# A change to a kernel

A Trainium2 kernel in raw Bass. Each change is traced through the code before it is run; then its result is given, and at the end why.

## The inputs

From the reference program:

~~~python
kernel_name = 'mk_perceiver_d2_seqx_r8_659c73'
~~~

The reference program's inputs, by name, type and shape:

~~~text
x: float32 [128, 32, 128]
ctx_1024: float32 [128, 257, 128]
L0_xattn_qkv_w: float32 [384, 128]
L0_xattn_kv_y_w: float32 [256, 128]
L0_xattn_proj_w: float32 [128, 128]
L0_xattn_proj_b: float32 [128]
L0_xattn_q_norm_w: float32 [8]
L0_xattn_k_norm_w: float32 [8]
L0_attn_Wq: float32 [128, 128]
L0_attn_bq: float32 [128]
L0_attn_Wk: float32 [128, 128]
L0_attn_bk: float32 [128]
L0_attn_Wv: float32 [128, 128]
L0_attn_bv: float32 [128]
L0_attn_Wp: float32 [128, 128]
L0_attn_bp: float32 [128]
L0_attn_lambda_q1: float32 [8, 1, 8]
L0_attn_lambda_k1: float32 [8, 1, 8]
L0_attn_lambda_q2: float32 [8, 1, 8]
L0_attn_lambda_k2: float32 [8, 1, 8]
L0_ffn_gate_w: float32 [64, 128]
L0_ffn_w_gate: float32 [64, 96, 128]
L0_ffn_w_up: float32 [64, 96, 128]
L0_ffn_w_down: float32 [64, 128, 96]
L1_xattn_W_qa: float32 [8, 128, 128]
L1_xattn_b_qa: float32 [8, 128]
L1_xattn_W_ka: float32 [8, 128, 128]
L1_xattn_b_ka: float32 [8, 128]
L1_xattn_W_va: float32 [8, 128, 128]
L1_xattn_b_va: float32 [8, 128]
L1_xattn_W_qt: float32 [8, 128, 128]
L1_xattn_b_qt: float32 [8, 128]
L1_xattn_W_kt: float32 [8, 128, 128]
L1_xattn_b_kt: float32 [8, 128]
L1_xattn_W_vt: float32 [8, 128, 128]
L1_xattn_b_vt: float32 [8, 128]
L1_xattn_W_o: float32 [8, 128, 128]
L1_xattn_b_o: float32 [8, 128]
L1_xattn_W_ffn: float32 [8, 128, 128]
L1_xattn_b_ffn: float32 [8, 128]
L1_xattn_gamma: float32 [8, 128]
L1_xattn_beta: float32 [8, 128]
L1_xattn_gating_factor: float32 [8]
L1_attn_Wq: float32 [128, 128]
L1_attn_bq: float32 [128]
L1_attn_Wk: float32 [128, 128]
L1_attn_bk: float32 [128]
L1_attn_Wv: float32 [128, 128]
L1_attn_bv: float32 [128]
L1_attn_Wo: float32 [128, 128]
L1_attn_bo: float32 [128]
L1_ffn_ln1_g: float32 [128]
L1_ffn_ln1_b: float32 [128]
L1_ffn_w_qkv: float32 [128, 384]
L1_ffn_b_qkv: float32 [384]
L1_ffn_w_o: float32 [128, 128]
L1_ffn_b_o: float32 [128]
L1_ffn_ln2_g: float32 [128]
L1_ffn_ln2_b: float32 [128]
L1_ffn_gate_w: float32 [128, 8]
L1_ffn_gate_b: float32 [8]
L1_ffn_W1: float32 [8, 128, 512]
L1_ffn_b1: float32 [8, 512]
L1_ffn_W2: float32 [8, 512, 128]
L1_ffn_b2: float32 [8, 128]
~~~

## The kernel

This version passes the check below. Parts that the changes do not touch are left out, as marked.

~~~python
import concourse.bass as bass
from concourse import mybir
from contextlib import ExitStack
from concourse.alu_op_type import AluOpType as ALU
FP32 = mybir.dt.float32
FP32R = mybir.dt.float32r
ACT = mybir.ActivationFunctionType
AX = mybir.AxisListType
P = 128
B, N, D = 128, 32, 128
M = 257
BT = P // N
TILES = B // BT
# ... lines 14 to 17 left out
SQUARES = ["x_q", "x_k", "x_v", "c_k", "c_v", "x_o",
# ... lines 19 to 21 left out
           "m_q", "m_k", "m_v", "m_o"]
COLS = ["x_qn", "x_kn", "a_bq", "a_bk",
        "y_bqa", "y_bqas", "y_bqt", "y_bqts", "y_bka", "y_bkas", "y_bkt", "y_bkts", "y_gamma", "y_beta",
# ... lines 25 to 31 stand in the diff
        if k == name:
            return at, w
        at += w
    raise KeyError(name)
def load_four(nc, eng, row, at, top):
    return nc.values_load_multi_w_load_instructions(row[:, at:at + 4], engines=(eng,), min_val=0, max_val=top,
                                                     skip_runtime_bounds_check_because="the table is clamped when it is made")[1]
class Signal:
    def __init__(self, sem, per=1, first=0):
        self.sem, self.per, self.first = sem, per, first
    def upto(self, tile, n=None):
        return tile * self.per + (self.per if n is None else n) + self.first
    def given(self, tile, n=None):
        value = self.upto(tile, n)
        return not isinstance(value, int) or value > 0
def bc(ap, shape):
    return ap.broadcast_to(list(shape))
def copy(pool, out, in_, one):
    for _ in in_.shape[2:]:
        one = one.unsqueeze(1)
    return pool.tensor_tensor(out, in_, bc(one, in_.shape), ALU.mult)
def signals(nc, prefix, names):
    out = {}
    for item in names.split():
        name, *more = item.split(":")
        out[name] = Signal(nc.alloc_semaphore(name=f"{prefix}_{name}"), *map(int, more))
    return out
def release(nc, *groups):
    nc.clear_and_free_semaphores([signal.sem for group in groups for signal in group])
    nc.all_engine_barrier()
# ... lines 62 to 70 left out
    act.activation(dst, log, ACT.Exp, scale=-0.5).then_inc(done.sem, 1)
def moments(dve, S, buf, slots, i, src, n="", after=None, each=True):
# ... lines 73 to 83 left out
    for s, t in slots:
        ins = dve.bn_aggr(mean[:, s, :], stats[:, s, :])
    ins.then_inc(S["mean" + n].sem, 1)
def normalize(dve, S, buf, slots, i, src, dst, n=""):
    _, mean, rstd = buf
# ... lines 89 to 92 left out
def self_attention(nc, sh, prefix, cfg):
    x, W, cols, rows = sh["x"], sh["W"], sh["cols"], sh["rows"]
# ... lines 95 to 100 left out
    GW = HG * (HD + 1)
# ... lines 102 to 108 left out
    S = signals(nc, prefix, "stats mean log rstd normed stats2 mean2 log2 rstd2 normed2 xT_turned xT qk_made q k "
                "kbd q_zeroed v_made vbd scored maxed shifted p inv p_turned pT mixed scaled biased o "
                "o_turned oT projected with_bias done:1:4")
    r = cfg.get("route")
    if r:
        R = signals(nc, prefix + "r", "stats mean log rstd normed turned xT logits_made logits top cut marked shifted exped "
                    "masked ranked based val found slots carry carried kept total part den inv weighted same scaled "
                    f"share ready gate_in:{16 if r.first else 32} own_bias")
        E, TOP, RK = r.E, r.TOP, P + r.E
    with ExitStack() as ctx:
        def sb(name, *shape):
            return ctx.enter_context(nc.sbuf_tensor(f"{prefix}_{name}", [P, SLOTS, *shape], FP32))
# ... lines 121 to 131 left out
        if r:
            def rb(name, *shape):
                return ctx.enter_context(nc.sbuf_tensor(f"{prefix}r_{name}", [P, SLOTS, *shape], FP32))
# ... lines 135 to 144 left out
        ps = ctx.enter_context(nc.psum_tensor(f"{prefix}_ps", [P, SLOTS, 2, WIDE], FP32))
        block = ctx.enter_context(nc.Block())
# ... lines 147 to 150 left out
        def run(eng, start, step, finish):
# ... lines 152 to 166 left out
            def _(sp):
                sp.dma_start(r.gate_w[:, :], r.gate_w_from).then_inc(R["gate_in"].sem, 16)
                if not r.first:
                    sp.dma_start(r.gate_b[:, :], r.gate_b_from.partition_broadcast(P)).then_inc(R["gate_in"].sem, 16)
# ... lines 171 to 212 left out
            def values(slots):
                for s, t in slots:
                    for b in range(BT):
                        for h in range(HG):
                            mm = pe.matmul(ps[h * N:(h + 1) * N, s, 0, b * D:(b + 1) * D],
                                           xT[:, s, b * N:(b + 1) * N], w("v"), start=True, stop=True)
                    mm.then_inc(S["v_made"].sem, 1)
# ... lines 220 to 428 left out
        def _(dve):
# ... lines 430 to 436 left out
            acc = sh["acc"]
# ... lines 438 to 449 left out
            def values(slots):
                for s, t in slots:
                    dve.wait_ge(S["v_made"].sem, S["v_made"].upto(t))
                    v = ps[:, s, 0, :].rearrange("p (b h d) -> p b h d", b=BT, h=H)
                    dve.tensor_tensor(vbd[:, s, :, :, 0:HD], v, bc(quad.unsqueeze(1).unsqueeze(3), (P, BT, H, HD)),
                                      ALU.mult).then_inc(S["vbd"].sem, 1)
# ... lines 456 to 460 left out
            def shift(slots):
# ... lines 462 to 500 left out
            def route_select(j):
                slots, mine, tiles = pair_of(j)
                dve.wait_ge(R["logits_made"].sem, R["logits_made"].upto(slots[-1][1]))
                for s, t in slots:
                    if r.first:
                        ins = dve.tensor_copy(logits[:, s, :], ps[:, s, 0, P:P + E])
                    else:
                        ins = dve.tensor_tensor(logits[:, s, :], ps[:, s, 0, P:P + E], r.gate_b[:, :], ALU.add)
# ... lines 509 to 514 left out
                    dve.memset(top[:, mine, TOP:8], LOWEST).then_inc(R["cut"].sem, 1)
                    dve.wait_ge(R["cut"].sem, R["cut"].upto(j))
                for s, t in slots:
                    ins = dve.match_replace(marked[:, s, :], top[:, s, :], logits[:, s, :], LOWEST)
# ... lines 519 to 524 left out
            def route_base(j):
                slots, mine, tiles = pair_of(j)
                dve.wait_ge(R["ranked"].sem, R["ranked"].upto(slots[-1][1]))
                for s, t in slots:
                    ins = dve.tensor_tensor(r.bases[:, t, :], ps[:, s, 0, RK:RK + E], sh["region"][:, 0:E], ALU.add)
                ins.then_inc(R["based"].sem, 1)
            def route_rest(j):
# ... lines 532 to 538 left out
                for s, t in slots:
                    ins = dve.max(top8[:, s, :], val[:, s, :])
                ins.then_inc(R["found"].sem, 1)
                dve.wait_ge(R["found"].sem, R["found"].upto(j))
                dve.tensor_scalar(r.idx[:, tiles, :], top8[:, mine, :], -1.0, None, ALU.add).then_inc(R["slots"].sem, 1)
# ... lines 544 to 571 left out
                dve.tensor_reduce(r.share[:, tiles, :].unsqueeze(3), scaled[:, :, :, :], AX.X, ALU.add)\
                    .then_inc(R["share"].sem, 1)
                dve.wait_ge(R["share"].sem, R["share"].upto(j))
            def residual(slots):
                for s, t in slots:
                    dve.wait_ge(S["with_bias"].sem, S["with_bias"].upto(t))
                    dve.tensor_tensor(res[:, t, :], res[:, t, :], y1[:, s, :], ALU.add).then_inc(S["done"].sem, 1)
# ... lines 579 to 584 stand in the diff
                        dve.wait_ge(R["gate_in"].sem, R["gate_in"].upto(0))
                first, second = slots_of(0, 0), slots_of(1, 1)
                measure(0, first)
                norm(0, first)
                measure(1, second)
                values(first)
# ... lines 591 to 635 left out
def differential_weight(nc, dve, sh, lam):
    step = Signal(nc.alloc_semaphore(name="lambda_step"))
# ... lines 638 to 656 left out
def cross_attention_one(nc, sh, d):
    x, W, cols, rows = sh["x"], sh["W"], sh["cols"], sh["rows"]
    ident, quad, pick, batch, same8 = sh["ident"], sh["quad"], sh["pick"], sh["batch"], sh["same8"]
# ... lines 660 to 662 left out
    KEYS = M + N
    UN = 2 * BT
    GW = HG * HD
# ... lines 666 to 669 left out
    S = signals(nc, "x", f"k_made:{BT} k_squared:{BT} kss:{BT} k_log:{BT} k_root:{BT} k:{BT} v_made:{BT} v:{BT} "
                f"kx_in:{BT} scored:{UN} maxed:{UN} exped:{UN} kept:{UN} turned:{UN} pT:{UN} mixed:{UN} "
                "stats mean log rstd normed xT_turned xT qk_made qk_squared qk_kept qkss qk_log qk_root qn kn "
                "q_wide own_made vx vl px_turned pxT mixed_all inv maskinv last_scaled spread masked summed "
                "o_made o_parts oT projected with_bias done")
    ctx_in = [Signal(nc.alloc_semaphore(name=f"x_ctx_in{s}"), 16) for s in range(2)]
    with ExitStack() as ctx:
        def sb(name, *shape):
            return ctx.enter_context(nc.sbuf_tensor(f"x_{name}", [P, *shape], FP32))
# ... lines 679 to 698 left out
        block = ctx.enter_context(nc.Block())
        def run(eng, tile, start, finish):
# ... lines 701 to 710 left out
        def _(sp):
            def load(t, s):
                if S["v_made"].given(t - 2):
                    sp.wait_ge(S["v_made"].sem, S["v_made"].upto(t - 2))
                sp.dma_start(ctxT[:, s, :, :], d["ctx"][:, bass.ds(t * BT, BT), :]).then_inc(ctx_in[s].sem, 16)
            load(0, 0)
            load(1, 1)
            sh["load_later"](sp)
            with sp.Fori(1, TILES // 2) as i:
                load(i * 2, 0)
                load(i * 2 + 1, 1)
            sp.wait_ge(sh["later"].sem, sh["later"].upto(0))
# ... lines 723 to 725 left out
        def _(pe):
            def scores(t, s, u):
# ... lines 728 to 734 left out
                for g in range(2):
                    gg = 2 * p + g
# ... lines 737 to 790 left out
            def values(t, s, j):
                pe.wait_ge(S["k_log"].sem, S["k_log"].upto(t, j + 1))
                for c in range(MC):
                    mm = pe.matmul(ps_y[:, c * D:(c + 1) * D], ctxT[:, s, j, c * P:(c + 1) * P], w("c_v"),
                                   start=True, stop=True)
                mm.then_inc(S["v_made"].sem, 1)
# ... lines 797 to 1024 left out
                copy(pool, kT[:, j % 2, M:KEYS], kn[:, s, j * N:(j + 1) * N], sh["one"]).then_inc(S["kx_in"].sem, 1)
# ... lines 1026 to 1034 left out
                copy(pool, pl[:, s, 2 * p:2 * p + 2, b:b + 1], prob[:, p, :, ML:M], sh["one"]).then_inc(S["kept"].sem, 1)
# ... lines 1036 to 1050 left out
            def tile(t, s, prev=True, nxt=True):
                n = 1 - s
                own_keys(t, s, 1)
                keep(t, s, 0)
                keep(t, s, 1)
                own_keys(t, s, 2)
                keep(t, s, 2)
                keep(t, s, 3)
                own_keys(t, s, 3)
                keep(t, s, 4)
                if nxt:
                    widen(t + 1, n)
                keep(t, s, 5)
                if nxt:
                    own_keys(t + 1, n, 0)
                keep(t, s, 6)
                if prev:
                    add(t - 1)
                keep(t, s, 7)
# ... lines 1070 to 1233 left out
    x, W, cols, rows = sh["x"], sh["W"], sh["cols"], sh["rows"]
    ident, quad, pick, acc = sh["ident"], sh["quad"], sh["pick"], sh["acc"]
# ... lines 1236 to 1244 left out
    S = signals(nc, "y", f"ka_made:{BT} kt_made:{BT} ka_parts:{BT} kt_parts:{BT} ka:{BT} kt:{BT} v_made:{BT} v:{BT} "
                f"scored:{UN} maxed:{UN} exped:{UN} kept:{UN} turned:{UN} pT:{UN} mixed:{UN} "
                "stats mean log rstd normed z_kept xT_turned xT q_made q_parts qa qt wide_a wide_t last_made "
                "vl_biased vl pl_turned plT mixed_all inv maskinv masked o_made oT projected with_bias done "
                "last_zeroed last_kept row_masks:3 w_rounded ctx_rounded:4 ctx_split:4 rope_in gate_in gate_exped gate:4 "
                "weighed summed gathered")
    rows_in = [Signal(nc.alloc_semaphore(name=f"y_rows_in{s}"), 16 * TOP1) for s in range(2)]
    ctx_in = [Signal(nc.alloc_semaphore(name=f"y_ctx_in{s}"), 16) for s in range(2)]
    with ExitStack() as ctx:
        def sb(name, *shape, p=P, dt=FP32):
            return ctx.enter_context(nc.sbuf_tensor(f"y_{name}", [p, *shape], dt))
# ... lines 1256 to 1271 left out
        last, vlb, vl = sb("last", 2, KB), sb("vlb", D, p=KB), sb("vl", 2, BT, D, p=KB)
# ... lines 1273 to 1278 left out
        picked, weighed, summed = sb("picked", 2, TOP1 * D), sb("weighed", TOP1, D), sb("summed", D)
        idy, w8, ys = sh["idy"], sh["w8"], d["ys"]
# ... lines 1281 to 1285 left out
        block = ctx.enter_context(nc.Block())
# ... lines 1287 to 1297 left out
        def _(sp):
            def load(t, s):
                if S["v_made"].given(t - 2):
                    sp.wait_ge(S["v_made"].sem, S["v_made"].upto(t - 2))
                sp.dma_start(ctxT[:, s, :, :], d["ctx"][:, bass.ds(t * BT, BT), :]).then_inc(ctx_in[s].sem, 16)
            sp.dma_start(rope[:, :, :], d["rope"]).then_inc(S["rope_in"].sem, 16)
            sp.dma_start(gate[:, 0:1], d["gating"].partition_broadcast(P)).then_inc(S["gate_in"].sem, 16)
            load(0, 0)
            load(1, 1)
            with sp.Fori(1, TILES // 2) as i:
                load(i * 2, 0)
                load(i * 2 + 1, 1)
        def w_parts(first, last=None):
# ... lines 1311 to 1383 left out
            def values(t, s, j):
                pe.wait_ge(S["kt_parts"].sem, S["kt_parts"].upto(t, j + 1))
                for c in range(MC):
                    mm = products(pe, ps_x[:, c * 2 * D:(c + 1) * 2 * D], ctx_parts(s, j, c * P, (c + 1) * P),
                                  w_parts("y_va", "y_vt"))
                mm.then_inc(S["v_made"].sem, 1)
# ... lines 1390 to 1595 left out
                copy(pool, pl[:, s, p, :, b:b + 1], prob[:, p, :, ML:M], sh["one"]).then_inc(S["kept"].sem, 1)
# ... lines 1597 to 1635 left out
                copy(pool, acc[:, bass.ds(t, 1), :], xn[:, :].unsqueeze(1), sh["one"]).then_inc(S["z_kept"].sem, 1)
# ... lines 1637 to 1644 left out
                copy(pool, w_hi[:, :, :], W[:, SPLIT:SPLIT + NW, :], sh["one"]).then_inc(S["w_rounded"].sem, 1)
# ... lines 1646 to 1878 left out
def feed_forward(nc, sh):
    x, acc, W, cols, rows = sh["x"], sh["acc"], sh["W"], sh["cols"], sh["rows"]
    g, b = COLS.index("y_gamma"), COLS.index("y_beta")
    S = signals(nc, "z", "stats mean log rstd normed turned xT made biased relued done:1:8")
    with ExitStack() as ctx:
        def sb(name, *shape):
            return ctx.enter_context(nc.sbuf_tensor(f"z_{name}", [P, MANY, *shape], FP32))
        stats, mean, rstd, logv = sb("stats", 6), sb("mean", 2), sb("rstd", 1), sb("logv", 1)
        xn, xT, y1, y2 = sb("xn", D), sb("xT", D), sb("y1", D), sb("y2", D)
        ps = ctx.enter_context(nc.psum_tensor("z_ps", [P, MANY, WIDE], FP32))
        block = ctx.enter_context(nc.Block())
        @block.tensor
        def _(pe):
            with pe.Fori(0, TILES // MANY) as i:
                slots = [(s, i * MANY + s) for s in range(MANY)]
                for s, t in slots:
                    pe.wait_ge(S["normed"].sem, S["normed"].upto(t))
                    pe.transpose(ps[:, s, 0:P], xn[:, s, :], sh["ident"]).then_inc(S["turned"].sem, 1)
                for s, t in slots:
                    pe.wait_ge(S["xT"].sem, S["xT"].upto(t))
                    pe.matmul(ps[:, s, P:2 * P], xT[:, s, :], W[:, SQUARES.index("y_f"), :], start=True, stop=True)\
                        .then_inc(S["made"].sem, 1)
        @block.scalar
        def _(act):
            with act.Fori(0, TILES // MANY) as i:
                slots = [(s, i * MANY + s) for s in range(MANY)]
                inverse_root(act, S["mean"], S["log"], S["rstd"], i, mean[:, :, 1:2], logv[:, :, :],
                             rstd[:, :, :], 1.0, sh["eps_ln"])
                for s, t in slots:
                    act.wait_ge(S["turned"].sem, S["turned"].upto(t))
                    act.activation(xT[:, s, :], ps[:, s, 0:P], ACT.Identity, bias=cols[:, b:b + 1],
                                   scale=cols[:, g:g + 1]).then_inc(S["xT"].sem, 1)
                for s, t in slots:
                    act.wait_ge(S["biased"].sem, S["biased"].upto(t))
                    act.activation(y2[:, s, :], y1[:, s, :], ACT.Relu).then_inc(S["relued"].sem, 1)
        @block.gpsimd
        def _(pool):
            with pool.Fori(0, TILES // MANY) as i:
                for s in range(MANY):
                    t = i * MANY + s
                    pool.wait_ge(S["relued"].sem, S["relued"].upto(t))
                    pool.tensor_tensor(x[:, bass.ds(t, 1), :], x[:, bass.ds(t, 1), :], y2[:, s:s + 1, :], ALU.add)\
                        .then_inc(S["done"].sem, 1)
        @block.vector
        def _(dve):
            dve.sem_inc(S["done"].sem, MANY)
            with dve.Fori(0, TILES // MANY) as i:
                slots = [(s, i * MANY + s) for s in range(MANY)]
                moments(dve, S, (stats, mean, rstd), slots, i, lambda s, t: acc[:, t, :])
                normalize(dve, S, (stats, mean, rstd), slots, i, lambda s, t: acc[:, t, :], lambda s, t: xn[:, s, :])
                for s, t in slots:
                    dve.wait_ge(S["made"].sem, S["made"].upto(t))
                    dve.tensor_tensor(y1[:, s, :], ps[:, s, P:2 * P], rows[:, ROWS.index("y_bf"), :], ALU.add)\
                        .then_inc(S["biased"].sem, 1)
    release(nc, S.values())
E1, F1, TOP1 = 64, 96, 8
E2, F2, TOP2 = 8, 512, 2
GROUP = 4
GROUPS = TILES // GROUP
LOWEST = -3e38
REGION = B * N + P
BLOCK = P
BLOCKS, BLOCKS2 = 320, 72
PAIRS = BLOCKS // 2
STARTS = B * N // BLOCK
RING = 8
class Routing:
    def __init__(self, nc, ctx, sh, d, prefix, E, TOP, BLOCKS, LATE, xs, normed, gate_w, gate_b, share=None, idy=None, scale=None, bias=None):
        def sb(name, *shape, dt=FP32, p=P):
            return ctx.enter_context(nc.sbuf_tensor(f"{prefix}_{name}", [p, *shape], dt))
        BF = mybir.dt.bfloat16
        self.prefix, self.E, self.TOP, self.BLOCKS, self.LATE, self.xs = prefix, E, TOP, BLOCKS, LATE, xs
        self.first, self.scale, self.bias = scale is None, scale, bias
        self.gate_w_from, self.gate_b_from = gate_w, gate_b
        self.gate_w, self.gate_b = sb("gate_w", E), sb("gate_b", E)
        self.normed = sb("rows", TILES, D) if normed is None else normed
        self.idx = sb("idx", TILES, 8, dt=mybir.dt.uint32)
        self.idy = sb("idy", TILES, 8, dt=mybir.dt.uint32) if idy is None else idy
        self.share = sb("share", TILES, TOP) if share is None else share
        self.masks, self.bases = sb("masks", TILES, E, dt=BF), sb("bases", TILES, E)
        self.carry, self.carry_bf = sb("carry", E), sb("carry_bf", E, dt=BF)
# ... lines 1960 to 1966 stand in the diff
def place_blocks(nc, sh, r, load):
# ... lines 1968 to 1973 stand in the diff
            return ctx.enter_context(nc.sbuf_tensor(f"{prefix}_{name}", [p, *shape], dt))
        BF = mybir.dt.bfloat16
        cnt, cmp, nb, nb_bf = sb("cnt", 1, p=E), sb("cmp", STARTS, p=E), sb("nb", 1, p=E), sb("nb_bf", P, dt=BF, p=E)
        shift, vals, tops = sb("shift", E), sb("vals", TILES, E), sb("tops", TILES, 8)
        last, ind = sb("last", 1, p=E), sb("ind", BLOCKS, dt=BF, p=E)
        line = sb("line", 4, BLOCKS, p=1)
        tails, zeros = sb("tails", E, dt=mybir.dt.int32, p=1), sb("zeros", D)
        ps = ctx.enter_context(nc.psum_tensor(f"{prefix}_ps", [P, MANY, WIDE], FP32))
        block = ctx.enter_context(nc.Block())
        @block.tensor
        def _(pe):
            pe.matmul(ps[0:E, 0, 0:1], r.carry_bf[:, :], r.ones[:, 0:1], start=True, stop=True)
            pe.matmul(ps[0:1, 4, 0:E], r.ones[:, 0:1], r.carry_bf[:, :], start=True, stop=True)\
                .then_inc(S["counted"].sem, 1)
            pe.wait_ge(S["blocks"].sem, S["blocks"].upto(0))
            pe.matmul(ps[0:E, 1, 0:1], r.upper[0:E, 0:E], nb_bf[:, 0:1], start=True, stop=True)
            pe.matmul(ps[:, 5, 0:E], nb_bf[:, :], r.upper[0:E, 0:E], start=True, stop=True).then_inc(S["first"].sem, 1)
            pe.wait_ge(S["ends"].sem, S["ends"].upto(0))
            pe.matmul(ps[0:1, 2, 0:BLOCKS], r.ones[0:E, 0:1], ind[:, :], start=True, stop=True)
            pe.matmul(ps[0:1, 3, 0:BLOCKS], nb_bf[:, 0:1], ind[:, :], start=True, stop=True).then_inc(S["started"].sem, 1)
        @block.sync
        def _(sp):
            load(sp)
            sp.wait_ge(S["zeros"].sem, S["zeros"].upto(0))
            sp.wait_ge(S["tails"].sem, S["tails"].upto(0))
# ... lines 1999 to 2004 stand in the diff
            pool.memset(zeros[:, :], 0.0).then_inc(S["zeros"].sem, 1)
# ... lines 2006 to 2011 stand in the diff
            dve.scalar_tensor_tensor(tails[:, :], ps[0:1, 4, 0:E], -1.0, sh["region"][0:1, 0:E], ALU.add, ALU.add)\
                .then_inc(S["tails"].sem, 1)
# ... lines 2014 to 2019 left out
            dve.tensor_copy(nb_bf[:, :], bc(nb[:, :], (E, P))).then_inc(S["blocks"].sem, 1)
            dve.wait_ge(S["first"].sem, S["first"].upto(0))
            dve.tensor_tensor(last[:, :], ps[0:E, 1, 0:1], nb[:, :], ALU.add).then_inc(step.sem, 1)
            dve.wait_ge(step.sem, step.upto(2))
            dve.tensor_scalar(ind[:, :], sh["blocks"][0:E, 0:BLOCKS], last[:, 0:1], None, ALU.is_ge).then_inc(S["ends"].sem, 1)
            dve.wait_ge(S["started"].sem, S["started"].upto(0))
            dve.tensor_scalar(line[:, 0, :], ps[0:1, 2, 0:BLOCKS], float(REGION), None, ALU.mult)
            dve.tensor_scalar(line[:, 1, :], ps[0:1, 2, 0:BLOCKS], float(E - 1), None, ALU.min)
            dve.tensor_scalar(line[:, 2, :], ps[0:1, 2, 0:BLOCKS], float(E), None, ALU.is_lt)
            dve.tensor_tensor(line[:, 3, :], sh["blocks"][0:1, 0:BLOCKS], ps[0:1, 3, 0:BLOCKS], ALU.subtract).then_inc(step.sem, 1)
            dve.wait_ge(step.sem, step.upto(3))
# ... lines 2031 to 2053 stand in the diff
            return ctx.enter_context(nc.sbuf_tensor(f"f_{name}", [p, *shape], dt))
        x, ident = sh["x"], sh["ident"]
        weights, tab = sb("weights", E1, 2 * F1 + D), r.tab
        xs, ys = d["xs"], d["ys"]
        held = Signal(nc.alloc_semaphore(name="f_weights_in"), 16)
        place_blocks(nc, sh, r, lambda sp: sp.dma_start(weights[:, :, :], d["w_one"]).then_inc(held.sem, 16))
        S = signals(nc, "fe", "xT_turned xT up_made silu hid h_turned hT down_made y_kept")
        x_in = [Signal(nc.alloc_semaphore(name=f"fe_x_in{s}"), 32) for s in range(RING)]
        y_out = [Signal(nc.alloc_semaphore(name=f"fe_y_out{s}"), 16) for s in range(RING)]
        with ExitStack() as inner:
            def sbi(name, *shape):
                return inner.enter_context(nc.sbuf_tensor(f"fe_{name}", [P, *shape], FP32))
            xg, yk = sbi("xg", RING, 2, D), sbi("yk", RING, 2, D)
# ... lines 2067 to 2076 left out
            def _(sp):
                at = {}
                def load(j):
                    s = j % RING
                    if j >= RING:
                        sp.wait_ge(S["xT_turned"].sem, S["xT_turned"].upto(j - RING))
# ... lines 2083 to 2085 left out
                    for c in range(2):
                        sp.dma_start(xg[:, s, c, :], xs[bass.ds(at[j][c], BLOCK), :]).then_inc(x_in[s].sem, 16)
# ... lines 2088 to 2124 left out
                        pe.wait_ge(S["y_kept"].sem, S["y_kept"].upto(j - 2))
# ... lines 2126 to 2142 left out
            def _(act):
# ... lines 2144 to 2156 left out
                def store(j):
                    s = j % RING
                    act.wait_ge(S["y_kept"].sem, S["y_kept"].upto(j))
                    act.dma_start(ys[j * 2 * BLOCK:(j + 1) * 2 * BLOCK, :].rearrange("(c p) d -> p c d", p=P),
                                  yk[:, s, :, :]).then_inc(y_out[s].sem, 16)
# ... lines 2162 to 2169 left out
                for s in range(RING):
                    act.wait_ge(y_out[s].sem, y_out[s].upto(PAIRS // RING - 1))
                act.preload_act_table_set("natural_log_exp_and_others")
            @block.vector
            def _(dve):
# ... lines 2175 to 2187 left out
                def keep_y(j):
                    b, s = j % 2, j % RING
                    dve.wait_ge(S["down_made"].sem, S["down_made"].upto(j))
                    if j >= RING:
                        dve.wait_ge(y_out[s].sem, y_out[s].upto(j // RING - 1))
                    dve.tensor_copy(yk[:, s, :, :], halves(ps_y, b, D)).then_inc(S["y_kept"].sem, 1)
# ... lines 2194 to 2198 left out
                    if j >= 0:
                        keep_y(j)
        release(nc, S.values(), x_in, y_out, [held])
# ... lines 2202 to 2212 stand in the diff
            sp.dma_start(w1[:, :, :], d["w1"]).then_inc(held.sem, 16)
            sp.dma_start(w2[:, :, :, :], d["w2"]).then_inc(held.sem, 16)
            sp.dma_start(b1[:, :, :], d["b1"].partition_broadcast(P)).then_inc(held.sem, 16)
            sp.dma_start(b2[:, :, :], d["b2"].partition_broadcast(P)).then_inc(held.sem, 16)
# ... lines 2217 to 2227 stand in the diff
            block = inner.enter_context(nc.Block())
            @block.sync
            def _(sp):
                for j in range(BLOCKS2):
                    s = j % RING
# ... lines 2233 to 2240 stand in the diff
                def find(j):
                    expert[j // 4] = load_four(nc, mybir.EngineType.PE, tab[0:1, 1, :], j, E2 - 1)
                def turn_x(j):
                    b, s = j % 2, j % RING
                    pe.wait_ge(x_in[s].sem, x_in[s].upto(j // RING))
# ... lines 2246 to 2263 left out
                def down(j):
                    b = j % 2
                    pe.wait_ge(S["hid"].sem, S["hid"].upto(j))
                    if j >= 2:
                        pe.wait_ge(S["y_kept"].sem, S["y_kept"].upto(j - 2))
# ... lines 2269 to 2272 left out
                pe.wait_ge(held.sem, held.upto(0))
# ... lines 2274 to 2285 left out
            def _(act):
                g, b_ = COLS.index("m_g2"), COLS.index("m_b2")
                def keep_xT(j):
# ... lines 2289 to 2292 left out
                    act.activation(xT[:, b, :], ps_x[:, b, 0:P], ACT.Identity, bias=cols[:, b_:b_ + 1],
                                   scale=cols[:, g:g + 1]).then_inc(S["xT"].sem, 1)
                def relu(j):
                    b = j % 2
                    act.wait_ge(S["h_turned"].sem, S["h_turned"].upto(j))
                    if j >= 2:
# ... lines 2299 to 2321 stand in the diff
                def keep_up(j):
                    b = j % 2
                    if j % 4 == 0:
                        expert[j // 4] = load_four(nc, mybir.EngineType.DVE, tab[0:1, 1, :], j, E2 - 1)
# ... lines 2326 to 2331 left out
                def keep_y(j):
                    b, s = j % 2, j % RING
                    dve.wait_ge(S["down_made"].sem, S["down_made"].upto(j))
                    if j >= RING:
                        dve.wait_ge(y_out[s].sem, y_out[s].upto(j // RING - 1))
                    dve.tensor_tensor(yk[:, s:s + 1, :], ps_y[:, b:b + 1, 0:D], b2[:, bass.ds(expert[j // 4][j % 4], 1), :], ALU.add)\
                        .then_inc(S["y_kept"].sem, 1)
                dve.wait_ge(held.sem, held.upto(0))
                for j in range(-2, BLOCKS2):
                    if j + 2 < BLOCKS2:
# ... lines 2342 to 2382 stand in the diff
B_CFG = dict(q="b_q", k="b_k", v="b_v", o="b_o", bq="b_bq", bk="b_bk", bv="b_bv", bo="b_bo")
M_CFG = dict(q="m_q", k="m_k", v="m_v", o="m_o", bq="m_bq", bk="m_bk", bv="m_bv", bo="m_bo",
             norm_g="m_g1", norm_b="m_b1", twice=True)
def perceiver(nc, d, out, phases="xafybme"):
    with ExitStack() as ctx:
        def sb(name, shape):
            return ctx.enter_context(nc.sbuf_tensor(name, shape, FP32))
        sh = {}
        x = sb("x", [P, TILES, D])
        W = sb("W", [P, len(SQUARES), D])
        cols = sb("cols", [P, len(COLS)])
        rows = sb("rows", [P, len(ROWS), D])
        consts = sb("consts", [P, sum(CONSTS.values())])
        lam_in, lam_prod, lam_sum = sb("lam_in", [P, 256]), sb("lam_prod", [P, 128]), sb("lam_sum", [P, 32])
        sh.update(x=x, W=W, cols=cols, rows=rows, lam_in=lam_in[:, :], lam_prod=lam_prod[:, :],
                  lam_sum=lam_sum[:, :], acc=sb("acc", [P, TILES, D]), w8=sb("w8", [P, TILES, TOP1]),
                  idy=ctx.enter_context(nc.sbuf_tensor("idy", [P, TILES, TOP1], mybir.dt.uint32)))
        sh["lambda_capped"] = Signal(nc.alloc_semaphore(name="lambda_capped"))
        sh["lambda_exped"] = Signal(nc.alloc_semaphore(name="lambda_exped"))
        for k in CONSTS:
            at, n = const_offset(k)
# ... lines 2404 to 2406 left out
        loaded = nc.alloc_semaphore(name="loaded")
        first = SQUARES.index("x_o") + 1
        later = Signal(nc.alloc_semaphore(name="later_loaded"), 48)
        def load_later(sp):
            sp.dma_start(W[:, first:, :], d["squares"][:, first:, :]).then_inc(later.sem, 16)
            sp.dma_start(rows[:, 1:, :], d["rows"][1:, :].partition_broadcast(P)).then_inc(later.sem, 16)
            sp.dma_start(lam_in[:, :], d["lam"].partition_broadcast(P)).then_inc(later.sem, 16)
        sh.update(load_later=load_later, later=later)
        with nc.Block() as block:
            @block.sync
            def _(sp):
                sp.dma_start(x[:, :, :], d["x"].rearrange("(t p) d -> p t d", p=P)).then_inc(loaded, 16)
                sp.dma_start(W[:, 0:first, :], d["squares"][:, 0:first, :]).then_inc(loaded, 16)
                sp.dma_start(cols[:, :], d["cols"]).then_inc(loaded, 16)
                sp.dma_start(consts[:, :], d["consts"]).then_inc(loaded, 16)
                sp.dma_start(rows[:, 0:1, :], d["rows"][0:1, :].partition_broadcast(P)).then_inc(loaded, 16)
                sp.wait_ge(loaded, 80)
            @block.vector
            def _(dve):
                dve.memset(eps[:, 0:1], LN_EPS)
                dve.memset(eps[:, 1:2], RMS_EPS)
            @block.scalar
            def _(act):
                act.preload_act_table_set("natural_log_exp_and_others")
        if "x" in phases:
            cross_attention_one(nc, sh, d)
        with ExitStack() as routed:
            r = Routing(nc, routed, sh, d, "f", E1, TOP1, BLOCKS, 3, d["xs"], sh["acc"], d["gate_one"], None,
                        share=sh["w8"], idy=sh["idy"])
# ... lines 2436 to 2442 left out
        with ExitStack() as routed:
            g, b = COLS.index("m_g2"), COLS.index("m_b2")
            r = Routing(nc, routed, sh, d, "g", E2, TOP2, BLOCKS2, 1, d["xs2"], None, d["gate_two"], d["gate_b"],
                        scale=cols[:, g:g + 1], bias=cols[:, b:b + 1])
# ... lines 2447 to 2450 left out
def _constants():
    import numpy as np
    p = np.arange(P)
    c = {
# ... lines 2455 to 2461 left out
        "own4s": (p[:, None] // 8 % 4 == np.arange(4)[None, :]) * 8.0 ** -0.5,
        "quad": p[:, None] // N == np.arange(16)[None, :] % 4,
        "pick": p[:, None] % N == np.arange(N)[None, :],
        "one": np.ones((P, 1)),
        "upper": p[:, None] < p[None, :],
        "region": np.tile(np.arange(E1) * REGION + 1, (P, 1)),
# ... lines 2468 to 2473 stand in the diff
    inv = 1.0 / 10000.0 ** (np.arange(0, hd, 2, dtype=np.float32) / np.float32(hd))
    angle = np.arange(M, dtype=np.float32)[None, :] * inv.astype(np.float32)[p % hd % 8][:, None]
    sign = np.where(p % 2 == 0, -1.0, 1.0)[:, None]
    rope = np.stack([np.cos(angle), np.sin(angle) * sign], axis=1).astype(np.float32)
    return np.concatenate([c[k].astype(np.float32) for k in CONSTS], axis=1), rope
def _layout(i):
# ... lines 2480 to 2522 left out
    return {k: np.ascontiguousarray(v) for k, v in a.items()}
def kernel(**inputs):
    import concourse.bacc as _bacc
    from concourse.bass_utils import run_bass_kernel_spmd as _run
    nc = _bacc.Bacc("TRN2", target_bir_lowering=False, num_devices=1)
    arrays = _layout(inputs)
# ... lines 2529 to 2536 stand in the diff
    r = _run(nc, [{k + "_dram": v for k, v in arrays.items()}], core_ids=[0])
    return r.results[0]["out"].reshape(B, N, D)
~~~

## The check

Each version is built for the chip and then run in the instruction-level simulator with its race detector on. The run must end, and the outputs must be finite and agree with the reference within bounds. A version can fail by a data race, a semaphore race, a deadlock, NaN or inf, wrong values, a read of memory that it has not written, or a refusal by the build. The simulator fills memory that was never written with NaN and refuses most reads of bytes that still belong to an earlier tile.

## Change 1, to the kernel above

~~~diff
--- before.py
+++ after.py
@@ -25,7 +25,8 @@
         "b_bq", "b_bk", "m_bq", "m_bk", "m_g1", "m_b1", "m_g2", "m_b2"]
 ROWS = ["x_bo", "a_bv", "a_bo", "y_bva", "y_bvt", "y_bo", "y_bf", "b_bv", "b_bo", "m_bv", "m_bo"]
 CONSTS = {"ident": 128, "same8": 128, "head8": 16, "head16": 8, "head8s": 16, "head16q": 4, "quad": 16, "own4": 4, "own4s": 4,
-          "pick": 32, "batch": 4, "iota": 8, "one": 1, "upper": 128, "region": 64, "starts": 32, "blocks": 320}
+          "pick": 32, "batch": 4, "iota": 8, "one": 1, "upper": 128, "region": 64, "starts": 32, "blocks": 320,
+          "dest": 64, "dump": 1}
 def const_offset(name):
     at = 0
     for k, w in CONSTS.items():
@@ -579,6 +580,9 @@
             def start():
                 if r:
                     dve.tensor_copy(r.upper[:, :], sh["upper"])
+                    if not r.first:
+                        dve.tensor_copy(r.dest[:, :, :].rearrange("p t k -> p (t k)"), sh["dest"])
+                        dve.tensor_copy(r.dump[:, :], sh["dump"])
                     dve.memset(r.ones[:, :], 1.0).then_inc(R["ready"].sem, 1)
                     dve.tensor_scalar(own_bias[:, :], own4, col("bk"), None, ALU.mult).then_inc(R["own_bias"].sem, 1)
                     if not r.first:
@@ -1960,7 +1964,16 @@
         self.upper, self.ones = sb("upper", P, dt=BF), sb("ones", P, dt=BF)
         self.tab = sb("tab", 2, BLOCKS, dt=mybir.dt.int32, p=1)
         self.scattered = Signal(nc.alloc_semaphore(name=f"{prefix}_scattered"), 16)
+        self.named = None if self.first else Signal(nc.alloc_semaphore(name=f"{prefix}_named"), 16)
+        if not self.first:
+            self.xs_to = d["xs2_to"]
+            self.dest = sb("dest", TILES, TOP, dt=mybir.dt.uint32)
+            self.dump = sb("dump", 1, dt=mybir.dt.uint32)
     def scatter(self, pool, t):
+        if not self.first:
+            for k in range(self.TOP):
+                pool.indirect_dma_start(out=self.xs_to, out_offset=bass.IndirectOffsetOnAxis(ap=self.idx[:, t, k:k + 1], axis=0),
+                                        in_=self.dest[:, t, k:k + 1], in_offset=None).then_inc(self.named.sem, 16)
         for k in range(self.TOP):
             pool.indirect_dma_start(out=self.xs, out_offset=bass.IndirectOffsetOnAxis(ap=self.idx[:, t, k:k + 1], axis=0),
                                     in_=self.normed[:, t, :], in_offset=None).then_inc(self.scattered.sem, 16)
@@ -1968,6 +1981,7 @@
     prefix, E, TOP, BLOCKS, xs, tab, idy = r.prefix, r.E, r.TOP, r.BLOCKS, r.xs, r.tab, r.idy
     S = signals(nc, prefix, "zeros tails counted cmp blocks first ends started table")
     zeroed = Signal(nc.alloc_semaphore(name=f"{prefix}_zeroed"), 16)
+    dumped = Signal(nc.alloc_semaphore(name=f"{prefix}_dumped"), 16)
     step = Signal(nc.alloc_semaphore(name=f"{prefix}_step"))
     with ExitStack() as ctx:
         def sb(name, *shape, dt=FP32, p=P):
@@ -1999,6 +2013,12 @@
             for e in range(E):
                 at = sp.value_load(tails[0:1, e:e + 1], min_val=e * REGION, max_val=e * REGION + B * N)
                 sp.dma_start(xs[bass.ds(at, BLOCK), :], zeros[:, :]).then_inc(zeroed.sem, 16)
+                if not r.first:
+                    sp.dma_start(r.xs_to[bass.ds(at, BLOCK), :], r.dump[:, :]).then_inc(dumped.sem, 16)
+            if not r.first:
+                sp.dma_start(xs[E * REGION:E * REGION + BLOCK, :], zeros[:, :]).then_inc(dumped.sem, 16)
+                sp.dma_start(r.xs_to[E * REGION:E * REGION + BLOCK, :], r.dump[:, :]).then_inc(dumped.sem, 16)
+                sp.wait_ge(dumped.sem, dumped.upto(E + 1))
             sp.wait_ge(zeroed.sem, zeroed.upto(E - 1))
         @block.gpsimd
         def _(pool):
@@ -2006,6 +2026,8 @@
             for t in range(TILES - 2 * r.LATE, TILES):
                 r.scatter(pool, t)
             pool.wait_ge(r.scattered.sem, r.scattered.upto(TILES * TOP - 1))
+            if not r.first:
+                pool.wait_ge(r.named.sem, r.named.upto(TILES * TOP - 1))
         @block.vector
         def _(dve):
             dve.wait_ge(S["counted"].sem, S["counted"].upto(0))
@@ -2031,23 +2053,28 @@
             dve.scalar_tensor_tensor(line[:, 0, :], line[:, 3, :], float(BLOCK), line[:, 0, :], ALU.mult, ALU.add)\
                 .then_inc(step.sem, 1)
             dve.wait_ge(step.sem, step.upto(4))
-            dve.tensor_tensor(tab[:, 0, :], line[:, 0, :], line[:, 2, :], ALU.mult)
-            dve.tensor_copy(tab[:, 1, :], line[:, 1, :])
-            dve.scalar_tensor_tensor(shift[:, :], ps[:, 5, 0:E], float(BLOCK), sh["region"][:, 0:E], ALU.mult, ALU.subtract)\
-                .then_inc(step.sem, 1)
-            dve.wait_ge(step.sem, step.upto(5))
-            dve.tensor_tensor(vals[:, :, :], r.bases[:, :, :], bc(shift[:, :].unsqueeze(1), (P, TILES, E)), ALU.add)\
-                .then_inc(step.sem, 1)
-            dve.wait_ge(step.sem, step.upto(6))
-            dve.tensor_tensor(vals[:, :, :], vals[:, :, :], r.masks[:, :, :], ALU.mult).then_inc(step.sem, 1)
-            dve.wait_ge(step.sem, step.upto(7))
-            for t in range(TILES):
-                ins = dve.max(tops[:, t, :], vals[:, t, :])
-            ins.then_inc(step.sem, 1)
-            dve.wait_ge(step.sem, step.upto(8))
-            dve.tensor_copy(idy[:, :, :], tops[:, :, :]).then_inc(S["table"].sem, 1)
-            dve.wait_ge(S["table"].sem, S["table"].upto(0))
-    release(nc, S.values(), [r.scattered, zeroed, step])
+            if not r.first:
+                dve.tensor_scalar(tab[:, 0, :], line[:, 0, :], float(E * REGION), None, ALU.min)
+                dve.tensor_copy(tab[:, 1, :], line[:, 1, :]).then_inc(S["table"].sem, 1)
+                dve.wait_ge(S["table"].sem, S["table"].upto(0))
+            else:
+                dve.tensor_tensor(tab[:, 0, :], line[:, 0, :], line[:, 2, :], ALU.mult)
+                dve.tensor_copy(tab[:, 1, :], line[:, 1, :])
+                dve.scalar_tensor_tensor(shift[:, :], ps[:, 5, 0:E], float(BLOCK), sh["region"][:, 0:E], ALU.mult, ALU.subtract)\
+                    .then_inc(step.sem, 1)
+                dve.wait_ge(step.sem, step.upto(5))
+                dve.tensor_tensor(vals[:, :, :], r.bases[:, :, :], bc(shift[:, :].unsqueeze(1), (P, TILES, E)), ALU.add)\
+                    .then_inc(step.sem, 1)
+                dve.wait_ge(step.sem, step.upto(6))
+                dve.tensor_tensor(vals[:, :, :], vals[:, :, :], r.masks[:, :, :], ALU.mult).then_inc(step.sem, 1)
+                dve.wait_ge(step.sem, step.upto(7))
+                for t in range(TILES):
+                    ins = dve.max(tops[:, t, :], vals[:, t, :])
+                ins.then_inc(step.sem, 1)
+                dve.wait_ge(step.sem, step.upto(8))
+                dve.tensor_copy(idy[:, :, :], tops[:, :, :]).then_inc(S["table"].sem, 1)
+                dve.wait_ge(S["table"].sem, S["table"].upto(0))
+    release(nc, S.values(), [r.scattered, zeroed, dumped, step], [] if r.first else [r.named])
 def experts_one(nc, sh, d, r):
     with ExitStack() as ctx:
         def sb(name, *shape, dt=FP32, p=P):
@@ -2202,11 +2229,11 @@
 def experts_two(nc, sh, d, out, r):
     K = F2 // P
     x, acc, ident, cols = sh["x"], sh["acc"], sh["ident"], sh["cols"]
-    xs, ys = d["xs2"], d["ys2"]
+    xs, xs_to, chosen = d["xs2"], d["xs2_to"], d["chosen"]
     with ExitStack() as ctx:
         def sb(name, *shape, dt=FP32, p=P):
             return ctx.enter_context(nc.sbuf_tensor(f"g_{name}", [p, *shape], dt))
-        share, idy, tab = r.share, r.idy, r.tab
+        share, tab = r.share, r.tab
         w1, w2, b1, b2 = sb("w1", E2, F2), sb("w2", E2, K, D), sb("b1", E2, F2), sb("b2", E2, D)
         held = Signal(nc.alloc_semaphore(name="g_weights_in"), 64)
         def load(sp):
@@ -2217,11 +2244,13 @@
         place_blocks(nc, sh, r, load)
         S = signals(nc, "ge", "xT_turned xT up_made up_kept h_turned hid down_made y_kept")
         x_in = [Signal(nc.alloc_semaphore(name=f"ge_x_in{s}"), 16) for s in range(RING)]
+        to_in = [Signal(nc.alloc_semaphore(name=f"ge_to_in{s}"), 16) for s in range(2 * RING)]
         y_out = [Signal(nc.alloc_semaphore(name=f"ge_y_out{s}"), 16) for s in range(RING)]
         with ExitStack() as inner:
             def sbi(name, *shape):
                 return inner.enter_context(nc.sbuf_tensor(f"ge_{name}", [P, *shape], FP32))
             xg, yk = sbi("xg", RING, D), sbi("yk", RING, D)
+            to = inner.enter_context(nc.sbuf_tensor("ge_to", [P, 2 * RING], mybir.dt.uint32))
             xT, up_s, hid = sbi("xT", 2, P), sbi("up", 2, K, P), sbi("hid", 2, K, P)
             ps_x, ps_u, ps_h, ps_y = (inner.enter_context(nc.psum_tensor(f"ge_ps_{n}", [P, 2, WIDE], FP32))
                                       for n in ("x", "u", "h", "y"))
@@ -2233,8 +2262,12 @@
                     if j >= RING:
                         sp.wait_ge(S["xT_turned"].sem, S["xT_turned"].upto(j - RING))
                     if j % 4 == 0:
-                        at = load_four(nc, mybir.EngineType.SP, tab[0:1, 0, :], j, E2 * REGION - BLOCK)
+                        at = load_four(nc, mybir.EngineType.SP, tab[0:1, 0, :], j, E2 * REGION)
                     sp.dma_start(xg[:, s, :], xs[bass.ds(at[j % 4], BLOCK), :]).then_inc(x_in[s].sem, 16)
+                    w = j % (2 * RING)
+                    if j >= 2 * RING:
+                        sp.wait_ge(y_out[s].sem, y_out[s].upto(j // RING - 2))
+                    sp.dma_start(to[:, w:w + 1], xs_to[bass.ds(at[j % 4], BLOCK), :]).then_inc(to_in[w].sem, 16)
             @block.tensor
             def _(pe):
                 expert = {}
@@ -2299,23 +2332,22 @@
                         act.wait_ge(S["down_made"].sem, S["down_made"].upto(j - 2))
                     act.activation(hid[:, b, :, :], ps_h[:, b, :].rearrange("p (k n) -> p k n", k=K), ACT.Relu)\
                         .then_inc(S["hid"].sem, 1)
-                def store(j):
-                    s = j % RING
-                    act.wait_ge(S["y_kept"].sem, S["y_kept"].upto(j))
-                    act.dma_start(ys[j * BLOCK:(j + 1) * BLOCK, :], yk[:, s, :]).then_inc(y_out[s].sem, 16)
                 for j in range(-3, BLOCKS2):
                     if j + 3 < BLOCKS2:
                         keep_xT(j + 3)
                     if 0 <= j + 1 < BLOCKS2:
                         relu(j + 1)
-                    if j >= 1:
-                        store(j - 1)
-                store(BLOCKS2 - 1)
-                for s in range(RING):
-                    act.wait_ge(y_out[s].sem, y_out[s].upto(BLOCKS2 // RING - 1))
             @block.gpsimd
             def _(pool):
                 pool.tensor_tensor(acc[:, :, :], acc[:, :, :], x[:, :, :], ALU.add)
+                for j in range(BLOCKS2):
+                    s, w = j % RING, j % (2 * RING)
+                    pool.wait_ge(to_in[w].sem, to_in[w].upto(j // (2 * RING)))
+                    pool.wait_ge(S["y_kept"].sem, S["y_kept"].upto(j))
+                    pool.indirect_dma_start(out=chosen, out_offset=bass.IndirectOffsetOnAxis(ap=to[:, w:w + 1], axis=0),
+                                            in_=yk[:, s, :], in_offset=None).then_inc(y_out[s].sem, 16)
+                for s in range(RING):
+                    pool.wait_ge(y_out[s].sem, y_out[s].upto(BLOCKS2 // RING - 1))
             @block.vector
             def _(dve):
                 expert = {}
@@ -2342,41 +2374,49 @@
                         keep_up(j + 2)
                     if j >= 0:
                         keep_y(j)
-        release(nc, S.values(), x_in, y_out, [held])
-        S = signals(nc, "gg", "halved added")
-        SLOT, RUN = 8, 4
-        rows_in = [Signal(nc.alloc_semaphore(name=f"gg_rows_in{s}"), 16 * TOP2) for s in range(SLOT)]
+        release(nc, S.values(), x_in, to_in, y_out, [held])
+        S = signals(nc, "gg", "first second added")
+        RUN = 4
+        picked = sb("picked", TOP2, TILES, D)
+        rows_in = [Signal(nc.alloc_semaphore(name=f"gg_rows_in{n}"), 16 * TOP2) for n in range(TILES // RUN)]
         stored = Signal(nc.alloc_semaphore(name="gg_stored"), 16)
-        picked = sb("picked", SLOT, TOP2, D)
         with nc.Block() as block:
+            @block.sync
+            def _(sp):
+                for n in range(TILES // RUN):
+                    run = slice(n * RUN, (n + 1) * RUN)
+                    for k in range(TOP2):
+                        rows = chosen[k * B * N:(k + 1) * B * N, :].rearrange("(p t) d -> p t d", t=TILES)
+                        sp.dma_start(picked[:, k, run, :], rows[:, run, :]).then_inc(rows_in[n].sem, 16)
+                table = out.rearrange("(t p) d -> p t d", p=P)
+                for n in range(TILES // RUN):
+                    run = slice(n * RUN, (n + 1) * RUN)
+                    sp.wait_ge(S["added"].sem, S["added"].upto(n))
+                    sp.dma_start(table[:, run, :], acc[:, run, :]).then_inc(stored.sem, 16)
+                sp.wait_ge(stored.sem, stored.upto(TILES // RUN - 1))
+            @block.scalar
+            def _(act):
+                for n in range(TILES // RUN):
+                    act.wait_ge(rows_in[n].sem, rows_in[n].upto(0))
+                    for t in range(n * RUN, (n + 1) * RUN):
+                        ins = act.activation(picked[:, 0, t, :], picked[:, 0, t, :], ACT.Identity, scale=share[:, t, 0:1])
+                    ins.then_inc(S["first"].sem, 1)
+            @block.vector
+            def _(dve):
+                for n in range(TILES // RUN):
+                    dve.wait_ge(rows_in[n].sem, rows_in[n].upto(0))
+                    for t in range(n * RUN, (n + 1) * RUN):
+                        ins = dve.scalar_tensor_tensor(acc[:, t, :], picked[:, 1, t, :], share[:, t, 1:2], acc[:, t, :],
+                                                       ALU.mult, ALU.add)
+                    ins.then_inc(S["second"].sem, 1)
             @block.gpsimd
             def _(pool):
-                for t in range(TILES):
-                    s = t % SLOT
-                    if t >= SLOT:
-                        pool.wait_ge(S["added"].sem, S["added"].upto(t - SLOT))
-                    for k in range(TOP2):
-                        pool.indirect_dma_start(out=picked[:, s, k, :], out_offset=None, in_=ys,
-                                                in_offset=bass.IndirectOffsetOnAxis(ap=idy[:, t, k:k + 1], axis=0))\
-                            .then_inc(rows_in[s].sem, 16)
-            @block.vector
-            def _(dve):
-                for t in range(TILES):
-                    s = t % SLOT
-                    dve.wait_ge(rows_in[s].sem, rows_in[s].upto(t // SLOT))
-                    dve.scalar_tensor_tensor(acc[:, t, :], picked[:, s, 0, :], share[:, t, 0:1], acc[:, t, :], ALU.mult,
-                                             ALU.add).then_inc(S["halved"].sem, 1)
-                    dve.wait_ge(S["halved"].sem, S["halved"].upto(t))
-                    dve.scalar_tensor_tensor(acc[:, t, :], picked[:, s, 1, :], share[:, t, 1:2], acc[:, t, :], ALU.mult,
-                                             ALU.add).then_inc(S["added"].sem, 1)
-            @block.sync
-            def _(sp):
-                table = out.rearrange("(t p) d -> p t d", p=P)
                 for n in range(TILES // RUN):
-                    sp.wait_ge(S["added"].sem, S["added"].upto((n + 1) * RUN - 1))
-                    sp.dma_start(table[:, n * RUN:(n + 1) * RUN, :], acc[:, n * RUN:(n + 1) * RUN, :])\
-                        .then_inc(stored.sem, 16)
-                sp.wait_ge(stored.sem, stored.upto(TILES // RUN - 1))
+                    run = slice(n * RUN, (n + 1) * RUN)
+                    pool.wait_ge(S["first"].sem, S["first"].upto(n))
+                    pool.wait_ge(S["second"].sem, S["second"].upto(n))
+                    pool.tensor_tensor(acc[:, run, :], acc[:, run, :], picked[:, 0, run, :], ALU.add)\
+                        .then_inc(S["added"].sem, 1)
     release(nc, S.values(), rows_in, [stored])
 A_CFG = dict(q="a_q", k="a_k", v="a_v", o="a_o", bq="a_bq", bk="a_bk", bv="a_bv", bo="a_bo")
 A_CFG["lambda"] = True
@@ -2468,6 +2508,9 @@
         "starts": np.tile(np.arange(STARTS) * BLOCK, (P, 1)),
         "blocks": np.tile(np.arange(BLOCKS), (P, 1)),
         "iota": np.tile(np.arange(E2), (P, 1)),
+        "dest": np.tile(np.arange(TOP2) * B * N, TILES)[None, :] + np.repeat(np.arange(TILES), TOP2)[None, :]
+        + p[:, None] * TILES,
+        "dump": TOP2 * B * N + p[:, None],
         "batch": p[:, None] // N == np.arange(BT)[None, :],
     }
     hd = 16
@@ -2529,8 +2572,9 @@
     d = {k: nc.dram_tensor(k + "_dram", v.shape, mybir.dt.from_np(v.dtype), kind="ExternalInput").ap()
          for k, v in arrays.items()}
     d["xs"] = nc.dram_tensor("f_xs", (E1 * REGION, D), FP32, kind="Internal").ap()
-    d["xs2"] = nc.dram_tensor("g_xs", (E2 * REGION, D), FP32, kind="Internal").ap()
-    d["ys2"] = nc.dram_tensor("g_ys", (BLOCKS2 * BLOCK, D), FP32, kind="Internal").ap()
+    d["xs2"] = nc.dram_tensor("g_xs", (E2 * REGION + BLOCK, D), FP32, kind="Internal").ap()
+    d["xs2_to"] = nc.dram_tensor("g_xs_to", (E2 * REGION + BLOCK, 1), mybir.dt.uint32, kind="Internal").ap()
+    d["chosen"] = nc.dram_tensor("g_chosen", (TOP2 * B * N + P, D), FP32, kind="Internal").ap()
     d["ys"] = nc.dram_tensor("f_ys", (BLOCKS * BLOCK, D), FP32, kind="Internal").ap()
     out = nc.dram_tensor("out", (B * N, D), FP32, kind="ExternalOutput").ap()
     perceiver(nc, d, out)
~~~

### Trace

1. The diff, hunk by hunk.
- `CONSTS` gains `dest` (64) and `dump` (1), so `consts` grows by 260 bytes per partition.
- `start()` in the routed attention copies both into `r.dest` and `r.dump` on the vector engine when `not r.first`.
- `Routing` gains `named`, `xs_to`, `dest` [P,32,2] uint32 and `dump` [P,1] uint32; `scatter` adds two 4-byte scatters per tile.
- `place_blocks`: `dumped`, extra tail DMAs, an extra zero block at `E * REGION`, a wait on `named`, and a shorter table for the second routing.
- `experts_two`: `to_in` (16 semaphores), `to` [P,16], the block address bound, and stores moved from ACT to indirect scatters on gpsimd into `chosen`.
- The tail: `picked` becomes [P,2,32,128], loaded by plain DMAs; ACT, vector and gpsimd share the sum.
- DRAM: `xs2` gains 128 rows; `xs2_to` has 33920 rows; `chosen` has 8320 rows; `ys2` goes.

2. Constants. With BT = 4 and TILES = 32, `np.tile(np.arange(TOP2) * B * N, TILES)` gives 0, 4096, 0, 4096, and so on; `np.repeat(np.arange(TILES), TOP2)` gives 0, 0, 1, 1. So column 2t+k is k·4096 + t + 32p, which has width 64 and matches `p (t k)`. `dump` is 8192 + p. All are exact in fp32 and convert to uint32.

3. Is `dest` written before the first scatter reads it? The copy precedes the vector engine's `route_rest`, which writes `r.idx` and increments `slots`. Between them lie vector waits on PE results. The pool loop itself is left out. Any scatter needing `idx` comes after that increment, provided its unseen wait is the one for `slots`. `dump` is first read in `place_blocks`, a later block.

4. `scatter`: `named` receives 32·2 increments of 16, 1024 in all, and `named.upto(63)` is 1024. Source [P,1] and target row width 1 are both uint32, so no cast occurs. The targets are the same distinct rows as the `xs` scatter. The semaphore is released with the others.

5. Tails. For E = 8, `dumped` gets 8 + 2 = 10 increments, 160; `dumped.upto(E + 1)` = 9·16 + 16 = 160. A tail starts at an expert's count and covers 128 rows, so it covers the rest of a partial last block without touching scattered rows. REGION is 4096 + 128 = 4224, so no tail enters the next region. The extra block is rows 33792 to 33919, the end of both tensors. Every row later read is therefore written.

6. Table. Used blocks give e·4224 + local·128, below 33792. Unused blocks have expert count 8 and a nonnegative local index, so `min` yields 33792. The bound `E2 * REGION` is 33792, and `bass.ds(at, 128)` ends at 33920. `line[:, 0]` is waited for by `step.upto(4)`. Expert ids remain clamped to 7.

7. Does the `to` ring overrun? At j = 0, w = 0 and no wait is needed. At j = 16, SP waits `y_out[0].upto(0)` = 16, which is scatter 0, the last reader of `to[:, 0]`. At j = 71, s = 7, w = 7, the wait is `upto(6)` = 112, which is scatter 55 = 71 − 16. Pool waits `to_in[7].upto(4)` = 80, the fifth load. The next load on a semaphore follows the prior reader, so increments cannot substitute for one another.

8. Can the loop stall? Scatter j needs `y_kept(j)`; `keep_y(j)` needs scatter j − 8; load j needs scatter j − 16. All dependencies point backwards, and pool's first add needs none of them. The final waits are `upto(8)` = 144 = 9·16 on each of eight semaphores. No cycle exists. `yk` reuse is closed by the same vector wait.

9. Are the destinations in `chosen` disjoint? Real rows are k·4096 + 32p + t, each once. Dump rows are 8192 + i, where i is the position in the tail or extra block. Each single DMA names each row once, since i runs over distinct values. Across DMAs they repeat. Total selections are 4096·2 = 8192, 64 full blocks; the sum of eight ceilings is at most 71, so between 1 and 8 blocks are unused. If the used count is 68, blocks 68, 69, 70 and 71 all load `to` from row 33792 and all scatter to rows 8192 to 8319.

10. What orders scatters 68 and 69? Pool waits only on `to_in[w]` and `y_kept(j)` before each. The vector's `keep_y(69)` waits for scatter 61, not 68. No `y_out` wait separates them until the loop ends. The Trainium skill's DMA page says two DMAs through the same engine or queue are not ordered without a wait on the first's completion semaphore. Thus two writes to the same DRAM bytes are unordered. They are also reachable between partial last blocks less than eight apart. The contents do not matter: the final reads stop at row 8191, so no value changes, but it is a write-write race.

11. How often? It needs two unused blocks, or a partial block whose tail overlaps an unused block nearby. The last used block is partial unless its expert's count is a multiple of 128; its dump rows start at position 0 and collide with the following unused block when that is within eight. With eight arbitrary counts, the padding averages about 512 rows, so several unused blocks are likely. The actual counts depend on inputs left out.

12. Final sum. `(p t) d` puts row 32p + t at `picked[p, k, t]`, matching step 2. The `idx` order descends by slot address, hence by expert, as the removed `idy` order did, so `share` keeps its pairing. `rows_in[n]` gets two DMAs and waits for all 32 counts. ACT changes only `picked[:, 0]`, vector reads `picked[:, 1]` and updates `acc`; pool waits for both before adding. SP stores after `added`. All operands of pool are in SBUF. This closes clean.

13. Space. `picked` grows from 8 to 32 KiB after the inner stack is released. Weights are 52 KiB, `x` and `acc` 32 KiB, `normed` 16 KiB; with the remaining printed tensors and the square weights the sum stays well under 208 KiB. Other phases grow by under 1 KiB, and their totals cannot be formed.

14. Addressing, counts, ring order and values hold. The fault left is step 10: repeated dump-row writes by scatters in flight together. It is harmless to the output, so a failure depends on the race detector resolving indirect destinations in DRAM. The forecast is a data race, with real room for a pass.

Verdict before the run: it fails with a data race (chance of passing: 48 in 100).

### Result

The version failed with a data race.

~~~text
RaceCondition: Single-core race (core 0)
WRITE(g_chosen) without proper synchronization with prior op WRITE(g_chosen) that updates ge_y_out4 to 16, but this WRITE only waited on ge_y_out4 >= 0 since its last clear or decrement (112 increments before that are not counted). Both are SDMA packets (numbered per (queue, engine) ring, over the whole run, in the order their producers registered them): prior is packet #644 on SWDGE queue 0 (qPoolDynamic) engine 9; current is packet #649 on SWDGE queue 0 (qPoolDynamic) engine 8: different SDMA engines of one queue, and nothing but a waited semaphore orders packets across engines. Remedy: wait [cut]
Prior Instruction I-40392 :  PL DMACopy out=[dt.float32@g_chosen_set:[[128, 8320], [1, 128]]] in=[dt.float32@ge_yk_set+512:[[1024, 128], [1, 128]], dt.uint32@ge_to_set+4:[[16, 128], [1, 1]], R[Pool_last_index_40390]] queue=qPoolDynamic mode=Copy oob_is_err=True cce_op=AluOpType.bypass single_packet=False ant_dge_precooked=False  update:S[ge_y_out4]+=16
Current Instruction I-40417 :  PL DMACopy out=[dt.float32@g_chosen_set:[[128, 8320], [1, 128]]] in=[dt.float32@ge_yk_set+128:[[1024, 128], [1, 128]], dt.uint32@ge_to_set+9:[[16, 128], [1, 1]], R[Pool_last_index_40415]] queue=qPoolDynamic mode=Copy oob_is_err=True cce_op=AluOpType.bypass single_packet=False ant_dge_precooked=False  update:S[ge_y_out1]+=16
~~~

## Trying a fix

Step 10 found this: yk offsets 512 and 128 with `to` columns 4 and 9, plus `ge_y_out4` reaching 16, make the prior scatter block 4 and the current one block 9, probably both partial. Distinct dump rows per tail and spare block remove the overlap without serialising scatters.

~~~diff
--- before.py
+++ after.py
@@ -27,5 +27,5 @@
 CONSTS = {"ident": 128, "same8": 128, "head8": 16, "head16": 8, "head8s": 16, "head16q": 4, "quad": 16, "own4": 4, "own4s": 4,
           "pick": 32, "batch": 4, "iota": 8, "one": 1, "upper": 128, "region": 64, "starts": 32, "blocks": 320,
-          "dest": 64, "dump": 1}
+          "dest": 64, "dump": 16}
 def const_offset(name):
     at = 0
@@ -1969,5 +1969,5 @@
             self.xs_to = d["xs2_to"]
             self.dest = sb("dest", TILES, TOP, dt=mybir.dt.uint32)
-            self.dump = sb("dump", 1, dt=mybir.dt.uint32)
+            self.dump = sb("dump", 2 * E, dt=mybir.dt.uint32)
     def scatter(self, pool, t):
         if not self.first:
@@ -2015,9 +2015,11 @@
                 sp.dma_start(xs[bass.ds(at, BLOCK), :], zeros[:, :]).then_inc(zeroed.sem, 16)
                 if not r.first:
-                    sp.dma_start(r.xs_to[bass.ds(at, BLOCK), :], r.dump[:, :]).then_inc(dumped.sem, 16)
+                    sp.dma_start(r.xs_to[bass.ds(at, BLOCK), :], r.dump[:, e:e + 1]).then_inc(dumped.sem, 16)
             if not r.first:
-                sp.dma_start(xs[E * REGION:E * REGION + BLOCK, :], zeros[:, :]).then_inc(dumped.sem, 16)
-                sp.dma_start(r.xs_to[E * REGION:E * REGION + BLOCK, :], r.dump[:, :]).then_inc(dumped.sem, 16)
-                sp.wait_ge(dumped.sem, dumped.upto(E + 1))
+                for e in range(E):
+                    at = E * REGION + e * BLOCK
+                    sp.dma_start(xs[at:at + BLOCK, :], zeros[:, :]).then_inc(dumped.sem, 16)
+                    sp.dma_start(r.xs_to[at:at + BLOCK, :], r.dump[:, E + e:E + e + 1]).then_inc(dumped.sem, 16)
+                sp.wait_ge(dumped.sem, dumped.upto(3 * E - 1))
             sp.wait_ge(zeroed.sem, zeroed.upto(E - 1))
         @block.gpsimd
@@ -2055,5 +2057,5 @@
             dve.wait_ge(step.sem, step.upto(4))
             if not r.first:
-                dve.tensor_scalar(tab[:, 0, :], line[:, 0, :], float(E * REGION), None, ALU.min)
+                dve.tensor_scalar(tab[:, 0, :], line[:, 0, :], float(E * REGION + (E - 1) * BLOCK), None, ALU.min)
                 dve.tensor_copy(tab[:, 1, :], line[:, 1, :]).then_inc(S["table"].sem, 1)
                 dve.wait_ge(S["table"].sem, S["table"].upto(0))
@@ -2263,5 +2265,5 @@
                         sp.wait_ge(S["xT_turned"].sem, S["xT_turned"].upto(j - RING))
                     if j % 4 == 0:
-                        at = load_four(nc, mybir.EngineType.SP, tab[0:1, 0, :], j, E2 * REGION)
+                        at = load_four(nc, mybir.EngineType.SP, tab[0:1, 0, :], j, E2 * REGION + (E2 - 1) * BLOCK)
                     sp.dma_start(xg[:, s, :], xs[bass.ds(at[j % 4], BLOCK), :]).then_inc(x_in[s].sem, 16)
                     w = j % (2 * RING)
@@ -2511,5 +2513,5 @@
         "dest": np.tile(np.arange(TOP2) * B * N, TILES)[None, :] + np.repeat(np.arange(TILES), TOP2)[None, :]
         + p[:, None] * TILES,
-        "dump": TOP2 * B * N + p[:, None],
+        "dump": TOP2 * B * N + np.arange(2 * E2)[None, :] * P + p[:, None],
         "batch": p[:, None] // N == np.arange(BT)[None, :],
     }
@@ -2573,7 +2575,7 @@
          for k, v in arrays.items()}
     d["xs"] = nc.dram_tensor("f_xs", (E1 * REGION, D), FP32, kind="Internal").ap()
-    d["xs2"] = nc.dram_tensor("g_xs", (E2 * REGION + BLOCK, D), FP32, kind="Internal").ap()
-    d["xs2_to"] = nc.dram_tensor("g_xs_to", (E2 * REGION + BLOCK, 1), mybir.dt.uint32, kind="Internal").ap()
-    d["chosen"] = nc.dram_tensor("g_chosen", (TOP2 * B * N + P, D), FP32, kind="Internal").ap()
+    d["xs2"] = nc.dram_tensor("g_xs", (E2 * (REGION + BLOCK), D), FP32, kind="Internal").ap()
+    d["xs2_to"] = nc.dram_tensor("g_xs_to", (E2 * (REGION + BLOCK), 1), mybir.dt.uint32, kind="Internal").ap()
+    d["chosen"] = nc.dram_tensor("g_chosen", (TOP2 * B * N + 2 * E2 * P, D), FP32, kind="Internal").ap()
     d["ys"] = nc.dram_tensor("f_ys", (BLOCKS * BLOCK, D), FP32, kind="Internal").ap()
     out = nc.dram_tensor("out", (B * N, D), FP32, kind="ExternalOutput").ap()
~~~

Each expert's tail now names its own 128 dump rows. The 64 or more used blocks leave at most eight spares, whose local indices 0 to 7 give separate addresses and dump rows. `dumped` gets 24 increments, 384, equal to `upto(23)`; the last address is 34688, ending at 34816. `consts` and `dump` each gain 60 bytes per partition. The remaining risks are space in phases not fully printed and a later fault that the race hid. Chance of passing: 85 in 100.

The patched version passed the check.

The run confirms that separate dump rows remove the reported race, and that neither the larger tensors nor the raised bound of `load_four` breaks the check; it was not run on a chip. It cures the fault and adds no order, so scatters still overlap. It gives up the single shared dump block: `sync` issues 14 more DMAs, and `chosen` grows by 1920 rows. No run tested the tail rows without the spare rows. The `ALU.min`, kept with a higher bound, no longer changes a value.

## Why change 1 failed

The message and the Trainium skill's DMA page give the rule: only a waited semaphore orders packets on different engines. Before a scatter, pool waits `to_in` and `y_kept(j)`, and the latter reaches back only to scatter j − 8. Before the change, stores went to `ys[j * BLOCK:(j + 1) * BLOCK, :]`, so padding landed in rows of its own block and needed no order between stores.

On a chip (not run) no result would change: the final reads stop at row 8191, so only the checker objects.

The trace in hindsight. Step 10 decided it: no wait orders nearby scatters, and it named "partial last blocks less than eight apart", the likely reported kind; its worked example, 68 and 69, was another pair. One sentence of step 11 is false: "It needs two unused blocks, or a partial block whose tail overlaps an unused block nearby". Two partial last blocks suffice; blocks 4 and 9 both lie below 64, so neither is unused. The count of used blocks in step 9 holds, and the patched version rests on it for its eight spares. The result settles step 14's doubt whether the detector resolves indirect destinations: neighbouring scatters before this pair were not reported, and the patched version passed with no order added between its scatters. Steps 3 and 13 rested on left-out lines; step 11's frequency was a guess about inputs.

To carry over. When plain stores to separate rows become indirect scatters, check that discarded rows also have distinct destinations among all scatters that can be in flight together, or that a semaphore wait orders the scatters that share a destination, since an unread dump row still counts as a write for the race detector.
